# Look-ahead of the row-maximum stage and placement of its transpose in the attention event schedule

A Trainium2 kernel in raw Bass, reviewed for correctness before it was run.

## The reference

~~~python
import numpy as np
import jax
import jax.numpy as jnp
def _softmax(x, axis=-1):
    return jax.nn.softmax(x, axis=axis)
def _gelu(x):
    return jax.nn.gelu(x, approximate=True)
def _silu(x):
    return jax.nn.silu(x)
def _sigmoid(x):
    return jax.nn.sigmoid(x)
def _layernorm(x, axis=-1, eps=1e-05):
    m = jnp.mean(x, axis=axis, keepdims=True)
    v = jnp.var(x, axis=axis, keepdims=True)
    return (x - m) / jnp.sqrt(v + eps)
def _scatter_add(tgt, idx, src, axis=0):
    return tgt.at[idx].add(src)
def _segment_sum(src, seg, n):
    return jax.ops.segment_sum(src, seg, n)
kernel_name = 'mk_flamingo_gated_d1_seqx_r8_948102'
def setup_inputs(seed: int=0):
    np.random.seed(seed)
    _w = jnp.asarray
    def _rec_inputs():
        import jax
        import jax.numpy as jnp
        _rk = jax.random.key(seed)
        x = -0.0002928 + 1 * jax.random.normal(jax.random.fold_in(_rk, 1), (16, 256, 128), jnp.float32)
        _lenS = 256 - jax.random.randint(jax.random.fold_in(_rk, 7), (16,), 0, max(1, 256 // 4) + 1, jnp.int32)
        _lenS2 = 1601 - jax.random.randint(jax.random.fold_in(_rk, 8), (16,), 0, max(1, 1601 // 4) + 1, jnp.int32)
        _ctx_1024P = jax.random.normal(jax.random.fold_in(_rk, 11), (16, 16, 128), jnp.float32)
        _ctx_1024c = jax.random.dirichlet(jax.random.fold_in(_rk, 511), 0.3 * jnp.ones((16,), jnp.float32), (16, 1601))
        _ctx_1024t = jnp.einsum('bsk,bkd->bsd', _ctx_1024c, _ctx_1024P)
        _ctx_1024t = _ctx_1024t * jax.lax.rsqrt(jnp.mean(jnp.square(_ctx_1024t)) + 1e-12) * 0.953939
        ctx_1024 = -1.39393e-06 + 0.999914 * (_ctx_1024t + 0.3 * jax.random.normal(jax.random.fold_in(_rk, 611), (16, 1601, 128), jnp.float32))
        _g = jax.random.normal(jax.random.fold_in(_rk, 9001), (2, 1), jnp.float32)
        _g = jnp.sign(_g) * jnp.maximum(jnp.abs(_g), 1.0) + (_g == 0) * 1.0
        g_xattn = _g[0]
        g_ffn = _g[1]
        return (x, ctx_1024, g_xattn, g_ffn)
    x, ctx_1024, g_xattn, g_ffn = _rec_inputs()
    def _L0_xattn_setup():
        import jax, jax.numpy as jnp
        import numpy as np
        SCALE = 0.125
        key = jax.random.key(seed)
        ks = jax.random.split(key, 7)
        B, N, Dq, Dkv, H = (2, 256, 128, 128, 16)
        Dh = Dq // H
        return {'q': jax.random.normal(ks[0], (B, N, Dq), dtype=jnp.float32), 'k': jax.random.normal(ks[1], (B, N, Dkv), dtype=jnp.float32), 'v': jax.random.normal(ks[2], (B, N, Dkv), dtype=jnp.float32), 'Wq': jax.random.normal(ks[3], (H, Dq, Dh), dtype=jnp.float32) * 0.02, 'Wk': jax.random.normal(ks[4], (H, Dkv, Dh), dtype=jnp.float32) * 0.02, 'Wv': jax.random.normal(ks[5], (H, Dkv, Dh), dtype=jnp.float32) * 0.02, 'Wo': jax.random.normal(ks[6], (Dq, Dq), dtype=jnp.float32) * 0.02}
    _L0_xattn_all = _L0_xattn_setup()
    _L0_xattn_in = {k: v for k, v in _L0_xattn_all.items() if k in ('Wq', 'Wk', 'Wv', 'Wo')}
    del _L0_xattn_all
    def _L0_ffn_setup():
        import jax, jax.numpy as jnp
        import numpy as np
        N_EMBD = 128
        NUM_EXPERTS = 8
        TOP_K = 2
        def new_gelu(x):
            c = jnp.sqrt(2.0 / jnp.pi).astype(x.dtype)
            return 0.5 * x * (1.0 + jnp.tanh(c * (x + 0.044715 * x ** 3)))
        key = jax.random.key(seed)
        ks = jax.random.split(key, 6)
        C, E, H = (N_EMBD, NUM_EXPERTS, 4 * N_EMBD)
        x = jax.random.normal(ks[0], (4, 256, C), dtype=jnp.float32)
        router_w = 0.02 * jax.random.normal(ks[1], (E, C), dtype=jnp.float32)
        w1 = 0.02 * jax.random.normal(ks[2], (E, H, C), dtype=jnp.float32)
        b1 = jnp.zeros((E, H), dtype=jnp.float32)
        w2 = 0.02 * jax.random.normal(ks[3], (E, C, H), dtype=jnp.float32)
        b2 = jnp.zeros((E, C), dtype=jnp.float32)
        return {'x': x, 'router_w': router_w, 'w1': w1, 'b1': b1, 'w2': w2, 'b2': b2}
    _L0_ffn_all = _L0_ffn_setup()
    _L0_ffn_in = {k: v for k, v in _L0_ffn_all.items() if k in ('router_w', 'w1', 'b1', 'w2', 'b2')}
    del _L0_ffn_all
    return {'x': x, 'ctx_1024': ctx_1024, 'g_xattn': g_xattn, 'g_ffn': g_ffn, 'L0_xattn_Wq': _L0_xattn_in['Wq'], 'L0_xattn_Wk': _L0_xattn_in['Wk'], 'L0_xattn_Wv': _L0_xattn_in['Wv'], 'L0_xattn_Wo': _L0_xattn_in['Wo'], 'L0_ffn_router_w': _L0_ffn_in['router_w'], 'L0_ffn_w1': _L0_ffn_in['w1'], 'L0_ffn_b1': _L0_ffn_in['b1'], 'L0_ffn_w2': _L0_ffn_in['w2'], 'L0_ffn_b2': _L0_ffn_in['b2']}
def reference(x, ctx_1024, g_xattn, g_ffn, L0_xattn_Wq, L0_xattn_Wk, L0_xattn_Wv, L0_xattn_Wo, L0_ffn_router_w, L0_ffn_w1, L0_ffn_b1, L0_ffn_w2, L0_ffn_b2):
    import jax
    import jax.numpy as jnp
    def _L0_xattn_ref(q, k, v, Wq, Wk, Wv, Wo):
        import jax, jax.numpy as jnp
        import numpy as np
        SCALE = 0.125
        qh = jnp.einsum('bnd,hde->bhne', q, Wq)
        kh = jnp.einsum('bmd,hde->bhme', k, Wk)
        vh = jnp.einsum('bmd,hde->bhme', v, Wv)
        scores = jnp.einsum('bhne,bhme->bhnm', qh, kh) * SCALE
        att = jax.nn.softmax(scores, axis=-1)
        out_h = jnp.einsum('bhnm,bhme->bhne', att, vh)
        B, H, N, Dh = out_h.shape
        concat = out_h.transpose(0, 2, 1, 3).reshape(B, N, H * Dh)
        return jnp.einsum('bnd,od->bno', concat, Wo)
    def _L0_ffn_ref(x, router_w, w1, b1, w2, b2):
        import jax, jax.numpy as jnp
        import numpy as np
        N_EMBD = 128
        NUM_EXPERTS = 8
        TOP_K = 2
        def new_gelu(x):
            c = jnp.sqrt(2.0 / jnp.pi).astype(x.dtype)
            return 0.5 * x * (1.0 + jnp.tanh(c * (x + 0.044715 * x ** 3)))
        B, T, C = x.shape
        E = router_w.shape[0]
        x_flat = x.reshape(B * T, C)
        router_logits = x_flat @ router_w.T
        router_probs = jax.nn.softmax(router_logits, axis=-1)
        top_k_probs, top_k_idx = jax.lax.top_k(router_probs, TOP_K)
        top_k_probs = top_k_probs / (top_k_probs.sum(axis=-1, keepdims=True) + 1e-08)
        cw = (jax.nn.one_hot(top_k_idx, E, dtype=x.dtype) * top_k_probs[..., None]).sum(axis=1)
        output = jnp.zeros_like(x_flat)
        for e in range(E):
            h = new_gelu(x_flat @ w1[e].T + b1[e])
            out_e = h @ w2[e].T + b2[e]
            output = output + cw[:, e:e + 1] * out_e
        return output.reshape(B, T, C)
    x = x + jnp.tanh(g_xattn[0]) * _L0_xattn_ref(_layernorm(x, axis=-1), ctx_1024, ctx_1024, L0_xattn_Wq, L0_xattn_Wk, L0_xattn_Wv, L0_xattn_Wo)
    x = x + jnp.tanh(g_ffn[0]) * _L0_ffn_ref(_layernorm(x, axis=-1), L0_ffn_router_w, L0_ffn_w1, L0_ffn_b1, L0_ffn_w2, L0_ffn_b2)
    return x
_drawn_inputs = setup_inputs
def setup_inputs(seed=0):
    import zlib
    import numpy as np
    out = dict(_drawn_inputs(seed))
    spreads = {'L0_ffn_b1': (0.0, 0.491), 'L0_ffn_b2': (0.0, 0.1)}
    factors = {'ctx_1024': 2.91, 'L0_xattn_Wq': 8.0, 'L0_xattn_Wk': 8.0}
    for name, (base, spread) in spreads.items():
        noise = np.random.default_rng([zlib.crc32(name.encode()), seed]).standard_normal(out[name].shape)
        drawn = base * np.exp(spread * noise) if base else spread * noise
        out[name] = jnp.asarray(drawn.astype(out[name].dtype))
    for name, factor in factors.items():
        out[name] = (out[name] * factor).astype(out[name].dtype)
    return out
~~~

## The kernel before

This version passed the check below.

Parts that the change does not touch are left out, as marked.

~~~python
import math
from contextlib import ExitStack
import concourse.bass as bass
import numpy as np
from concourse import mybir
F32 = mybir.dt.float32
F32R = mybir.dt.float32r
I32 = mybir.dt.int32
ALU = mybir.AluOpType
ACT = mybir.ActivationFunctionType
AX = mybir.AxisListType
B, N, D = 16, 256, 128
M = 1601
H, DH = 16, 8
NE, HID = 8, 512
P = 128
SCALE = 0.125
LN_EPS = 1e-5
TOPK_EPS = 1e-8
NT = N // P
TILES = B * NT
HG = 4
NG = H // HG
KT = -(-M // P)
UNITS = NG * KT
WIN = 402
WSTART = [0, 400, 800, M - WIN]
NW = len(WSTART)
KCH = [(0, 401), (401, 400), (801, 400), (1201, 400)]
VCH = [(0, 4), (4, 4), (8, 4), (12, 1)]
VC = DH + 1
VW = VC * (H - 1) + 32
PARTS = 3
MAXROW = PARTS * HG * DH
SCORE_ROWS = MAXROW + 2
LAG = 3
AHEAD = KT + 5
ST_BUFS = 3
MX_BUFS = 3
PT_BUFS = 8
BLK = 512
NBLK = B * N // BLK
BT = BLK // P
HC = HID // P
CHUNKS = NBLK * NE * HC
RING = 4
HP_BUFS = 3
HLAG = 3
CWB = 3
K_PART, Q_PART = (0, 1, 0), (0, 0, 1)
GUESS = float(0x5F3759DF)
NEWTON = 3
NEXT_AT = {0: ("N", "X"), 6: ("X",), 10: ("Q",), 14: ("K", 0), 16: ("K", 1), 18: ("K", 2),
           20: ("K", 3), 23: ("PK", 0), 28: ("V", 0), 29: ("PK", 1), 30: ("V", 1), 32: ("V", 2),
           34: ("V", 3), 37: ("PK", 2), 42: ("PK", 3)}
LAST_AT = {4: ("F1", 1), 8: ("F2",), 12: ("F3",), 14: ("N", "L"), 24: ("L",), 26: ("R",),
           29: ("E",)}
MOE_AT = {38: ("W", 0), 40: ("XS", 0), 42: ("W", 1), 45: ("W", 2), 48: ("W", 3)}
TAIL_AT = {1: ("F1", 1), 4: ("F2",), 6: ("F3",), 7: ("N", "L"), 14: ("L",), 16: ("R",), 18: ("E",)}
EARLY = sum(e[0] == "W" for e in MOE_AT.values())
HALF_AT, TURN_AT = 44, 9
def key_rows(kt):
    return min(P, M - kt * P)
def schedule():
    ev = []
    n_max = HG * NT * NW
    n_groups = B * NG
    def at_batch(e, b):
        return e + (b,) if e[0] == "N" else e[:1] + (b,) + e[1:]
    def last(v):
        return v % KT == KT - 1
    def maxima(v):
        windows = []
        for G, kt in (divmod(v, KT), divmod(v + 1, KT)):
            if G < n_groups:
                windows += [[("MX", G, m)] for m in range(kt * n_max // KT, (kt + 1) * n_max // KT)]
                if kt == KT - 1:
                    windows[-1].append(("MF", G))
        parts = [[] for _ in range(5)]
        for i, w in enumerate(windows):
            parts[i * 5 // len(windows)] += w
        return parts
    ev += [("N", "X", 0)] + [("K", 0, c) for c in range(len(KCH))] + [("X", 0), ("Q", 0)]
    ev += [("PK", 0, 0), ("PK", 0, 1)]
    ev += [("V", 0, c) for c in range(len(VCH))]
    for v in range(0, AHEAD, 2):
        ev += sum(maxima(v), [])
        if v == KT + 1:
            ev += [("MT", 0), ("PK", 0, 2), ("PK", 0, 3)]
    for u in range(B * UNITS):
        b, r = divmod(u, UNITS)
        G = u // KT
        if u % 2 == 0:
            parts = maxima(u + AHEAD)
        copy = [("PC", (u - LAG) // KT)] if u >= LAG and last(u - LAG) else []
        ev += copy * (u % 2) + [("S", u, 0)] + parts.pop(0)
        ev += [("S", u, 1)] + copy * (1 - u % 2) + parts.pop(0)
        if u % 2 and u >= LAG:
            ev += [("PV", v) for v in (u - LAG, u - LAG + 1) if v % 2 or not last(v)]
        elif u % 2 == 0 and u >= LAG and last(u - LAG + 1):
            ev.append(("PV", u - LAG + 1))
        if u % 2:
            ev += parts.pop(0)
        if u % KT == TURN_AT and G + 1 < n_groups:
            ev.append(("MT", G + 1))
        if b + 1 < B and r in NEXT_AT:
            ev.append(at_batch(NEXT_AT[r], b + 1))
        if b > 0 and r in LAST_AT:
            ev.append(at_batch(LAST_AT[r], b - 1))
        if r == HALF_AT:
            ev.append(("F1", b, 0))
        if b == B - 1 and r in MOE_AT:
            ev.append(MOE_AT[r])
    ev += [("PV", B * UNITS - n) for n in range(LAG - 1, 0, -1)] + [("PC", n_groups - 1)]
    return ev, {q: at_batch(e, B - 1) for q, e in TAIL_AT.items()}
def uses_shared_bank(e):
    return e[0] in ("X", "Q", "V", "MT", "F1", "F2", "F3", "L", "R") or e[0] == "K" and e[1] > 0
def build(nc, x, ctxT, gates, wq, wk, wv, woT, rwT, w1T, b1T, w2T, b2T, ident, ehots, out):
    events, tail = schedule()
    all_events = events + [tail[q] for q in sorted(tail)]
    misc_no = {}
    for e in all_events:
        if uses_shared_bank(e):
            misc_no[e] = len(misc_no)
    norms = [e[1:] for e in all_events if e[0] == "N"]
    norm_no = {e: i for i, e in enumerate(norms)}
    ctx = ExitStack()
    with ctx:
        def sb(name, shape, dt=F32):
            return ctx.enter_context(nc.sbuf_tensor(name, shape, dt))
        def sem(name):
            return ctx.enter_context(nc.semaphore(name))
        def carve(flat, sizes):
            at, parts = 0, []
            for n in sizes:
                parts.append(flat[:, at:at + n])
                at += n
            return parts
        x_sb = sb("x_sb", [P, TILES, D])
        xn2T = sb("xn2T", [P, B * N])
        kpack = sb("kpack", [P, 2, NG, M], F32R)
        khl = sb("khl", [P, 2, M], F32R)
        qmask = sb("qmask", [P, 2, NG, HG, N], F32R)
        qhl = sb("qhl", [P, 2, N], F32R)
        arena = sb("arena", [P, 2 * M + 2 * KT * VW + PT_BUFS * BLK])
        ctx_f, vaug_f, pt_f = carve(arena, [2 * M, 2 * KT * VW, PT_BUFS * BLK])
        ctx_sb = ctx_f.rearrange("p (k m) -> p k m", k=2)
        vaug = vaug_f.rearrange("p (k t w) -> p k t w", k=2, t=KT)
        pt = pt_f.rearrange("p (k n) -> p k n", k=PT_BUFS)
        hf, cwb, yt, acc = carve(arena, [RING * BLK, CWB * BLK, 2 * BLK, 2 * BLK])
        hf, cwb, yt, acc = (v.rearrange("p (k n) -> p k n", n=BLK) for v in (hf, cwb, yt, acc))
        halves = kpack[:, :, :, :].rearrange("p a g m -> p a (g m)")
        def weights(n, ex):
            at = (ex % EARLY * 3 + n) * HID
            return halves[:, ex // EARLY, at:at + HID]
        w2l, hh, hl = carve(qmask[:, :, :, :, :].rearrange("p a g j n -> p (a g j n)"),
                            [NE * HID, RING * BLK, RING * BLK])
        hh, hl = (v.rearrange("p (k n) -> p k n", n=BLK) for v in (hh, hl))
        xh, xl, cwT = carve(khl[:, :, :].rearrange("p s m -> p (s m)"), [2 * BLK] * 3)
        xh, xl, cwT = (v.rearrange("p (k n) -> p k n", n=BLK) for v in (xh, xl, cwT))
        wq_sb, wk_sb, wv_sb, wo_sb = (sb(n, [P, D]) for n in ("wq_sb", "wk_sb", "wv_sb", "wo_sb"))
        id_sb = sb("id_sb", [P, P])
        rw_sb = sb("rw_sb", [P, NE])
        wraw = sb("wraw", [P, 2, 2, HID])
        b1_sb = sb("b1_sb", [P, NE * HC])
        b2_sb = sb("b2_sb", [P, NE])
        gate = sb("gate", [P, 2])
        tgate = sb("tgate", [P, 2])
        xn = sb("xn", [P, NT, D])
        xnT = sb("xnT", [P, N])
        pv_sb = sb("pv_sb", [P, 2, BLK])
        conc = sb("conc", [P, NT, NG, HG, DH])
        concT = sb("concT", [P, N])
        rden = sb("rden", [P, NT * H // 2])
        mx = sb("mx", [P, NT * HG, NW])
        nmx = sb("nmx", [P, NT * HG])
        mxhl = sb("mxhl", [P, NT, 2, HG], F32R)
        mxT = sb("mxT", [2 * HG, N], F32R)
        bst = sb("bst", [P, NT, 6])
        stat = sb("stat", [P, NT, 2])
        var = sb("var", [P, NT])
        half = sb("half", [P, NT], I32)
        rstd = sb("rstd", [P, NT])
        tmp = sb("tmp", [P, NT])
        lg = sb("lg", [P, TILES, NE])
        cw = sb("cw", [P, NT, NE])
        cwhl = sb("cwhl", [P, TILES, 2, NE], F32R)
        eq = sb("eq", [P, NT, NE])
        oh1 = sb("oh1", [P, NT, NE])
        top = sb("top", [P, 4, NT])
        rank = sb("rank", [P, NE])
        ehot_f = sb("ehot_f", [2 * NE, NE])
        ehot = sb("ehot", [2 * NE, NE, P], F32R)
        bank = [ctx.enter_context(nc.psum_tensor(f"bank{i}", [P, BLK], F32)) for i in range(8)]
        st, mxp, pv, misc = bank[0:ST_BUFS], bank[3:3 + MX_BUFS], bank[6], bank[7]
        hp, spread, turn, yp = bank[0:HP_BUFS], bank[3], bank[4], bank[5:7]
        s_w = sem("s_w")
        s_w2 = sem("s_w2")
        s_x0 = sem("s_x0")
        s_x = sem("s_x")
        s_ctx = [sem("s_ctx0"), sem("s_ctx1")]
        s_wraw = [sem("s_wraw0"), sem("s_wraw1")]
        s_fill = sem("s_fill")
        s_init = sem("s_init")
        s_seed = sem("s_seed")
        s_pool = sem("s_pool")
        s_tanh = sem("s_tanh")
        s_xn = sem("s_xn")
        s_misc = sem("s_misc")
        s_k0 = sem("s_k0")
        s_xnT = sem("s_xnT")
        s_qhi = sem("s_qhi")
        s_qlo = sem("s_qlo")
        s_khi = sem("s_khi")
        s_klo = sem("s_klo")
        s_qd = [[sem(f"s_qd{i}{g}") for g in range(NG)] for i in range(2)]
        s_kd = [[sem(f"s_kd{i}{g}") for g in range(NG)] for i in range(2)]
        s_v = sem("s_v")
        s_mxp = sem("s_mxp")
        s_red = sem("s_red")
        s_mxhl = sem("s_mxhl")
        s_mxT = sem("s_mxT")
        s_mxd = [sem("s_mxd0"), sem("s_mxd1")]
        s_st = sem("s_st")
        s_exp = sem("s_exp")
        s_pv = sem("s_pv")
        s_pvs = sem("s_pvs")
        s_conc = sem("s_conc")
        s_concT = sem("s_concT")
        s_dve = sem("s_dve")
        s_res = sem("s_res")
        s_x2T = sem("s_x2T")
        s_lgt = sem("s_lgt")
        s_lg = sem("s_lg")
        s_pe = sem("s_pe")
        s_cw = sem("s_cw")
        s_wh = sem("s_wh")
        s_wl = sem("s_wl")
        s_xh = sem("s_xh")
        s_xl = sem("s_xl")
        s_hp = sem("s_hp")
        s_hg = sem("s_hg")
        s_hh = sem("s_hh")
        s_hl = sem("s_hl")
        s_f2 = sem("s_f2")
        s_cwp = sem("s_cwp")
        s_cwT = sem("s_cwT")
        s_cbp = sem("s_cbp")
        s_cb = sem("s_cb")
        s_yt = sem("s_yt")
        s_acc = sem("s_acc")
        s_tp = sem("s_tp")
        s_o = sem("s_o")
        s_out = sem("s_out")
        signal = {"X": s_xnT, "Q": s_qlo, "K": s_klo, "V": s_v, "MT": s_mxT, "F1": s_conc,
                  "F2": s_concT, "F3": s_res, "L": s_x2T, "R": s_lgt}
        uses = dict.fromkeys(signal, 0)
        read_out = []
        for e in misc_no:
            uses[e[0]] += 1
            read_out.append((signal[e[0]], uses[e[0]]))
# ... lines 262 to 379 left out
        def _(eng):
# ... lines 381 to 386 left out
            def attend(e):
                nonlocal n_mx
                kind = e[0]
                if kind == "S":
                    u, p = e[1:]
                    b, r = divmod(u, UNITS)
                    g, kt = divmod(r, KT)
                    G, c, n = b * NG + g, 2 * u + p, key_rows(kt)
                    wait(s_fill, 3)
# ... lines 396 to 423 left out
                elif kind == "PV":
                    u = e[1]
                    b, r = divmod(u, UNITS)
                    g, kt = divmod(r, KT)
                    n = key_rows(kt)
                    wait(s_v, len(VCH) * (b + 1))
                    wait(s_pvs, b * NG + g)
                    for j in range(HG):
# ... lines 432 to 434 left out
                        ins = eng.matmul(
                            pv[32 * j:32 * j + 32, (g % 2) * N:(g % 2 + 1) * N],
                            vaug[0:n, b % 2, kt, VC * h:VC * h + 32],
                            pt[0:n, (2 * u + j // 2) % PT_BUFS, (j % 2) * N:(j % 2 + 1) * N],
                            start=(kt == 0), stop=(kt == KT - 1), tile_position=(0, 32 * j))
                    ins.then_inc(s_pv, 1)
                elif kind in ("X", "L"):
# ... lines 442 to 578 left out
        def _(eng):
# ... lines 580 to 583 left out
            def attend(e):
                kind = e[0]
                if kind == "S":
                    u, p = e[1:]
                    c, n = 2 * u + p, key_rows(u % KT)
                    wait(s_st, c + 1)
                    wait(s_pv, (c - PT_BUFS) // 2 + 1)
                    eng.activation(pt[0:n, c % PT_BUFS, :], st[c % ST_BUFS][0:n, :], ACT.Exp,
                                   scale=SCALE).then_inc(s_exp, 1)
                elif kind == "PC":
                    b, g = divmod(e[1], NG)
                    wait(s_pv, KT * (e[1] + 1))
                    if b > 0:
                        wait(s_misc, misc_no["F1", b - 1, g // 2] + 1)
# ... lines 598 to 636 left out
                elif kind == "MT":
                    G = e[1]
# ... lines 639 to 706 left out
        def _(eng):
# ... lines 708 to 815 left out
            def attend(e):
# ... lines 817 to 830 left out
                elif kind == "MF":
                    G = e[1]
# ... lines 833 to 950 left out
N_INIT = 1 + NE
_INS = ["x", "ctxT", "gates", "wq", "wk", "wv", "woT", "rwT", "w1T", "b1T", "w2T", "b2T", "ident",
        "ehots"]
def _lay_out(i):
    a = {k: np.asarray(v) for k, v in i.items()}
    heads = lambda w: w.transpose(1, 0, 2).reshape(D, D)
    return {
# ... lines 958 to 971 left out
        "ehots": np.tile(np.eye(NE, dtype=np.float32), (2, 1)),
    }
def kernel(**inputs):
# ... lines 975 to 979 left out
    for name in _INS:
        a = np.ascontiguousarray(laid[name])
        arrays[f"in_{name}"] = a
        args.append(nc.dram_tensor(f"in_{name}", a.shape, mybir.dt.from_np(a.dtype),
                                   kind="ExternalInput").ap())
    out = nc.dram_tensor("out_x", (B * N, D), F32, kind="ExternalOutput").ap()
# ... lines 986 to 989 left out
~~~

## The change

The kernel orders all its attention work in one event list. The pass that finds each softmax row's maximum (`MX`, `MF`) runs a fixed number of units ahead of the scores that use it. This version raises that lead from 18 to 20 units and moves the transpose of the finished maxima (`MT`) from unit 9 to unit 8 of each group. The maxima then reach the query rows earlier, and the score matmuls of the next group should wait less for them.

~~~diff
--- before.py
+++ after.py
@@ -33,9 +33,9 @@
 PARTS = 3
 MAXROW = PARTS * HG * DH
 SCORE_ROWS = MAXROW + 2
 LAG = 3
-AHEAD = KT + 5
+AHEAD = KT + 7
 ST_BUFS = 3
 MX_BUFS = 3
 PT_BUFS = 8
 BLK = 512
@@ -57,9 +57,9 @@
            29: ("E",)}
 MOE_AT = {38: ("W", 0), 40: ("XS", 0), 42: ("W", 1), 45: ("W", 2), 48: ("W", 3)}
 TAIL_AT = {1: ("F1", 1), 4: ("F2",), 6: ("F3",), 7: ("N", "L"), 14: ("L",), 16: ("R",), 18: ("E",)}
 EARLY = sum(e[0] == "W" for e in MOE_AT.values())
-HALF_AT, TURN_AT = 44, 9
+HALF_AT, TURN_AT = 44, 8
 def key_rows(kt):
     return min(P, M - kt * P)
 def schedule():
     ev = []
~~~

## The check

The check is the build for the chip, then a run in the instruction-level simulator with its race detector on. The run must end, and the outputs must be finite and agree with the reference within bounds. The ways it can end:

A. it passes
B. a data race: two accesses to the same memory (SBUF, PSUM or DRAM) that nothing orders, a PSUM bank conflict among them
C. a semaphore race: a wait that different increments can meet, or an increment or clear that is not ordered with a wait and can change what the wait sees
D. deadlock or hang: instructions wait on each other for ever, whether the build finds the cycle, the simulator stops, or the run times out
E. NaN or inf turns up in an output or on the way
F. wrong values: finite, but they differ from the reference by more than the check allows
G. a read of memory that was never written or still holds another tile's data, or an access out of bounds
H. the build refuses the kernel: no space, an operand or instruction that the hardware rules do not allow, or a check of the builder such as low-precision accumulation
I. the chip stops the program with an error

## The review, before the run

Basis: `KT` is 13, `UNITS` 52, `n_max` 32, and there are 64 groups and 832 units. `AHEAD` goes from 18 to 20. In the code shown, both constants are used only inside `schedule()`.

**Coverage of the maxima.** 20 is even, so the prologue `range(0, AHEAD, 2)` ends at v=18 and the main loop resumes at `maxima(0 + 20)`. No unit is skipped or repeated. Each even u pops two of the five parts and the next odd u pops three. The final pair is 830 and 831, issued at u=810; later calls give five empty lists. Safe.

**`MF` before `MT`.** `MF(G+1)` belongs to unit 13G+25. With lead 20 it is issued at 13G+5, or in the pair that begins at 13G+4. In both parities it is out by 13G+6. `MT(G+1)` is now at 13G+8, so the order holds. Lowering `TURN_AT` alone would have been tight, because with lead 18 `MF` falls at 13G+7 or 13G+8. The two edits fit together. `MT(0)` still follows `maxima(14)`, while `MF(0)` is in `maxima(12)`.

**Single buffers `mx`, `mxhl`, `mxT`.** The `mx` windows stay in the same relative order as their `MF`. `MF(G+1)` at about 13G+5 overwrites `mxhl`, which `MT(G)` read at 13(G-1)+8 = 13G-5, ten units earlier. Successive `MT` events stay 13 units apart, so reuse of `mxT` after its DMA has the same spacing.

**DMA semaphores `s_mxd`.** They appear to alternate by group. The transfer for G+2 follows `MT(G+2)` at 13G+21, which is behind the first score of G at 13G in the tensor queue. Increments for two groups on one semaphore should therefore not mix. Scores of G+1 start at 13G+13, five units after their `MT`.

**Inputs of the earlier maxima.** Maxima of batch b+1 now begin at r=32 instead of 34. `Q` is at r=10 and `PK` 0 at r=23. Group 1 starts at r=45 against `PK` 1 at 29. Groups 2 and 3 start at r=6 and r=19 of the next batch, against `PK` at 37 and 42. In batch 0, group 2 starts at u=6 and its `PK` is in the prologue. Every producer still precedes its consumer in the list. `kpack` and `qmask` have two slots, so b+1 still replaces b-1, whose scores are over.

**Shared bank `misc`.** This is the place that deserves the least trust. `MT` moves to r=8, 21, 34 and 47, so two pairs swap. `MT` now comes before `F2` of the previous batch at r=8, and before `V` 3 at r=34. Neither pair exchanges data. `misc_no` and `read_out` are rebuilt from the new list, and `signal[e[0]], uses[e[0]]` counts each kind separately, so the numbers follow the swap. `wait(s_misc, misc_no["F1", b - 1, g // 2] + 1)` is a lookup too. The cost is a stall between adjacent users of the bank.

**Deadlock.** If every engine walks this same list, a cycle needs an event that waits on a later one. None of the moved events becomes such a producer. `PC`, `PV` and `S` do not change relative order, and `s_pv`, `s_exp` and `s_st` counts use u alone.

**MoE overlays.** Maxima now end at about r=31 of the last batch, and the last `MT` is at r=34. The first weight event is at r=38 and uses `kpack` half 0, which belonged to batch 14. `XS` at r=40 uses `khl`, whose last `PK` was in batch 14. The margin grows.

**PSUM and numerics.** The three `mxp` banks keep their rotation. The values computed and the shapes do not change, and no tile is added.

**What remains.** Parts of the engine bodies are not visible. A write-after-read there could have been covered only by `V` 3 or `F2` preceding `MT`. That is unlikely, since only one of the four `MT` events per batch followed each of those events so closely.

A 0.92, B 0.03, C 0.01, D 0.025, E 0.002, F 0.005, G 0.005, H 0.002, I 0.001.

Forecast: A.

## The result

The version failed with a data race.

~~~text
PsumBankConflict: PSUM bank conflict (core 0): PE WRITE(bank7) and the earlier Activation READ(bank7) both use PSUM bank 7, partitions 0-31, and nothing orders them: the earlier instruction is Activation instruction #62 and engine PE is only synchronized with Activation instructions through #60. Two engines may not access one 2048-byte PSUM bank within the same 32-partition quadrant at the same time, reads included and whether or not their bytes overlap (here partitions 0-127 on Activation and 0-7 on PE): the bank is one single-ported RAM per partition and the hardware does not arbitrate. On trn2 the NEFF runs to completion and NRT reports TRAINIUM_NC_ERROR_TYPE_PSUM_COLLISION (NRT_EXEC_COMPLETED_WITH_ERR, code 1004), a colliding read can return corrupted data and a colliding Activation or DVE write is mostly dropped; measured for every pairing of a PE write, an Activation read or write and a DVE read or write in one block, clean across quadrants and across banks. Order the two with a semaphore wait, or put them on different banks. (neuron-cc's scheduler fences such pairs, in a pass concourse does not run; Tile serializes the accesses to each PSUM bank.)
Prior Instruction I-17069 : ACT Activation wait:S[s_misc]>=14 out=[dt.float32r@khl_set+1201:[[3202, 128], [1, 400]]] in=[dt.float32@bank7_set:[[512, 128], [1, 400]], 0, 1, 0] func=ActivationFunctionType.Copy  update:S[s_khi]++1
Current Instruction I-2852 :  PE Matmult wait:S[s_mxhl]>=3 out=[dt.float32@bank7_set:[[512, 8], [1, 128]]] in=[dt.float32@id_sb_set:[[128, 128], [1, 128]], dt.float32@mxhl_set:[[16, 128], [1, 8]]] start_tensor_calc=True stop_tensor_calc=True is_transpose=True tile_size=(128, 32) tile_position=(0, 0) 
~~~

## The repair

A later version passed the same check. Against the failing version:

~~~diff
--- before.py
+++ after.py
@@ -249,18 +249,19 @@
         s_cb = sem("s_cb")
         s_yt = sem("s_yt")
         s_acc = sem("s_acc")
         s_tp = sem("s_tp")
         s_o = sem("s_o")
         s_out = sem("s_out")
         signal = {"X": s_xnT, "Q": s_qlo, "K": s_klo, "V": s_v, "MT": s_mxT, "F1": s_conc,
                   "F2": s_concT, "F3": s_res, "L": s_x2T, "R": s_lgt}
         uses = dict.fromkeys(signal, 0)
+        uses["K"] = len(KCH)
         read_out = []
         for e in misc_no:
             uses[e[0]] += 1
             read_out.append((signal[e[0]], uses[e[0]]))
         block = ctx.enter_context(nc.Block())
         def waiter(eng):
             seen = {}
             def wait(s, value):
                 if value > seen.get(id(s), 0):
~~~

## Why

The fault is a miscounted target for the guard on the shared PSUM bank. `bank[7]` is `misc`. For each of its users, `read_out` records the semaphore and value meant to show that its contents have been read. The count rises only over `misc_no`:

`uses[e[0]] += 1`

`read_out.append((signal[e[0]], uses[e[0]]))`

`uses_shared_bank` admits K only with `e[0] == "K" and e[1] > 0`, so the four batch-0 K events are not counted. By the repair, they do raise `s_klo`. K(b, c) is therefore recorded as 4(b-1)+c+1 where the semaphore really reaches 4b+c+1. Every K target is four low, and already met when batch b's K events begin.

The message fits. Users of the bank in list order are X(0), Q(0), V(0, 0..3) and MT(0), numbers 0 to 6. Then come X(1) 7, MT(1) 8, Q(1) 9, K(1, 0..3) 10 to 13 and MT(2) 14. The earlier instruction waits for `S[s_misc]>=14` and writes 400 columns at `khl_set+1201`, so it is the ScalarE copy of K(1, 3), number 13. The later one waits for `S[s_mxhl]>=3` and transposes `mxhl`, so it is MT(2). Its recorded guard is `s_klo` 4, reached in batch 0; it needed 8.

The previous version has the same counting lines but also had incidental order. K(1, 3) closes unit 20. With `TURN_AT` 9, MT(2) came in unit 22 after score c=45. Three `st` buffers make that score wait for the exp of c=42, which follows the K copy on ScalarE. With 8, MT(2) comes in unit 21 after c=43, which needs only the exp of c=40. On ScalarE the order is exp 40, exp 41, K copy. That matches "through #60" against #62 in spacing; the absolute numbers cannot be counted here.

`AHEAD` mattered too. With 18, MF(2) fell in unit 21, after K(1, 3); with 20 it falls in unit 19. If MF's engine also does the low-part step behind `s_klo`, `s_mxhl` had given a second order, which is now gone. K to K was spaced two units apart and still is. K(b, 3) to the next MT is one unit apart in batches 1 to 15, so fifteen places are exposed.

The repair is one line, `uses["K"] = len(KCH)`. K(1, 3) becomes (`s_klo`, 8), and MT(2) truly waits for the chunk to be read. This cures the fault: it restores the intended order and leaves `AHEAD` and `TURN_AT` alone. Its pass also supports the batch-0 increments. K(15, 3) now records 64, and batches 1 to 15 give only 60 at one per chunk.

Not settled: which engine raises `s_klo`, how the tensor queue applies `read_out`, and whether either constant alone would have failed (not run).

## On a chip

Yes, harm is possible: a TensorE write and a ScalarE read may touch one bank and quadrant together, which the Trainium skill's PSUM page measures as raising `PSUM_COLLISION` (status 1004) with mostly wrong data for the reader. Without an exact overlap, a transpose that lands first would still overwrite key columns not yet read. Whether the two meet in time on a chip was not run.

## The review in hindsight

The review named the right place, the shared bank, then closed it too soon: "`misc_no` and `read_out` are rebuilt from the new list, and `signal[e[0]], uses[e[0]]` counts each kind separately, so the numbers follow the swap." That shows the numbers follow the list. It does not show that they equal the semaphore's value.

The visible lines raised the question. The list holds `[("K", 0, c) for c in range(len(KCH))]`, `uses_shared_bank` drops exactly those, and `signal` maps every K to `s_klo`. K is the only kind counted in part. Whether batch 0 raises `s_klo` lies in lines left out, so it could not be proved, but it was an open suspicion.

The second slip was, on the shared bank, to look only at pairs that changed order: "could have been covered only by `V` 3 or `F2` preceding `MT`". K 3 at r=20 and MT kept their order, but their gap fell from two units to one. Checking that gap against the three score banks shows that the score waits no longer order the pair, which leaves no guard visible in the printed lines but `s_klo`.

The review checked the earlier MF for its place before MT and for its buffer, but not for an order that its later position may have given by chance.

## What to carry to other kernels

When a wait target is computed by counting events, check that the count includes every event that raises that semaphore, including those that skip the guarded resource. A target that is too low can be met early and then guards nothing. When a schedule constant moves, check pairs whose distance shrinks as well as pairs that swap, and for each name the wait that orders them. A previous pass may have rested on spacing alone.
